# Attention preparation on the vector engine (order of the value-bias add and the third bf16 part) and the final store to DRAM in pieces

A Trainium2 kernel in raw Bass, reviewed for correctness before it was run.

## The reference

~~~python
import numpy as np
import jax
import jax.numpy as jnp
def _softmax(x, axis=-1):
    return jax.nn.softmax(x, axis=axis)
def _gelu(x):
    return jax.nn.gelu(x, approximate=True)
def _silu(x):
    return jax.nn.silu(x)
def _sigmoid(x):
    return jax.nn.sigmoid(x)
def _layernorm(x, axis=-1, eps=1e-05):
    m = jnp.mean(x, axis=axis, keepdims=True)
    v = jnp.var(x, axis=axis, keepdims=True)
    return (x - m) / jnp.sqrt(v + eps)
def _scatter_add(tgt, idx, src, axis=0):
    return tgt.at[idx].add(src)
def _segment_sum(src, seg, n):
    return jax.ops.segment_sum(src, seg, n)
kernel_name = 'mk_macaron_d2_jaxref_r8_0b451f'
def setup_inputs(seed: int=0):
    np.random.seed(seed)
    _w = jnp.asarray
    def _L0_attn_setup():
        import jax, jax.numpy as jnp
        import numpy as np
        B, N, C = (4, 256, 128)
        H = 16
        D = C // H
        SCALE = D ** (-0.5)
        key = jax.random.key(seed)
        ks = jax.random.split(key, 5)
        x = jax.random.normal(ks[0], (B, N, C), dtype=jnp.float32)
        w_qkv = jax.random.normal(ks[1], (3 * C, C), dtype=jnp.float32) * C ** (-0.5)
        b_qkv = jax.random.normal(ks[2], (3 * C,), dtype=jnp.float32) * 0.02
        w_proj = jax.random.normal(ks[3], (C, C), dtype=jnp.float32) * C ** (-0.5)
        b_proj = jax.random.normal(ks[4], (C,), dtype=jnp.float32) * 0.02
        return {'x': x, 'w_qkv': w_qkv, 'b_qkv': b_qkv, 'w_proj': w_proj, 'b_proj': b_proj}
    _L0_attn_in = _L0_attn_setup()
    def _L0_ffn_setup():
        import jax, jax.numpy as jnp
        import numpy as np
        JITTER_EPS = 0.01
        NEG_INF = -jnp.inf
        def sparsemixer_eval(scores, jitter_eps):
            m1 = jnp.max(scores, axis=-1, keepdims=True)
            ind1 = jnp.argmax(scores, axis=-1)
            factor1 = jnp.maximum(jnp.abs(scores), m1)
            mask1 = jax.lax.stop_gradient((m1 - scores) / factor1 > 2.0 * jitter_eps)
            gates1 = jax.nn.softmax(jnp.where(mask1, NEG_INF, scores), axis=-1)
            mult1 = jnp.take_along_axis(gates1, ind1[:, None], axis=-1)[:, 0]
            E = scores.shape[-1]
            onehot1 = ind1[:, None] == jnp.arange(E)[None, :]
            masked_scores = jnp.where(onehot1, NEG_INF, scores)
            m2 = jnp.max(masked_scores, axis=-1, keepdims=True)
            ind2 = jnp.argmax(masked_scores, axis=-1)
            factor2 = jnp.maximum(jnp.abs(scores), m2)
            mask2 = jax.lax.stop_gradient((m2 - scores) / factor2 > 2.0 * jitter_eps)
            gates2 = jax.nn.softmax(jnp.where(mask2, NEG_INF, masked_scores), axis=-1)
            mult2 = jnp.take_along_axis(gates2, ind2[:, None], axis=-1)[:, 0]
            multiplier = jnp.stack([mult1, mult2], axis=-1)
            selected = jnp.stack([ind1, ind2], axis=-1)
            return (multiplier, selected)
        key = jax.random.key(seed)
        k0, k1, k2, k3, k4 = jax.random.split(key, 5)
        B, S, H, F, E = (2, 128, 128, 256, 8)
        scale = 0.02
        return {'hidden_states': jax.random.normal(k0, (B, S, H), dtype=jnp.float32), 'router_w': jax.random.normal(k1, (E, H), dtype=jnp.float32) * scale, 'w_gate': jax.random.normal(k2, (E, F, H), dtype=jnp.float32) * scale, 'w_up': jax.random.normal(k3, (E, F, H), dtype=jnp.float32) * scale, 'w_down': jax.random.normal(k4, (E, H, F), dtype=jnp.float32) * scale}
    _L0_ffn_in = _L0_ffn_setup()
    def _L1_attn_setup():
        import math
        import jax, jax.numpy as jnp
        import numpy as np
        D_MODEL = 128
        N_HEADS = 16
        HEAD_DIM = D_MODEL // N_HEADS
        B, L = (2, 256)
        EPS = 1e-05
        def _gammas():
            return jnp.array([1.0 - 2.0 ** (-5 - math.floor(8 * i / N_HEADS)) for i in range(N_HEADS)], dtype=jnp.float32)
        def _decay_mask(seq_len):
            idx = jnp.arange(seq_len)
            diff = idx[:, None] - idx[None, :]
            g = _gammas()[:, None, None]
            pow_ = g ** jnp.maximum(diff, 0).astype(jnp.float32)
            return jnp.where(diff >= 0, pow_, 0.0)
        key = jax.random.key(seed)
        ks = jax.random.split(key, 7)
        s = 1.0 / math.sqrt(D_MODEL)
        x = jax.random.normal(ks[0], (B, L, D_MODEL), dtype=jnp.float32)
        Wq = jax.random.normal(ks[1], (N_HEADS, D_MODEL, HEAD_DIM), dtype=jnp.float32) * s
        Wk = jax.random.normal(ks[2], (N_HEADS, D_MODEL, HEAD_DIM), dtype=jnp.float32) * s
        Wv = jax.random.normal(ks[3], (N_HEADS, D_MODEL, HEAD_DIM), dtype=jnp.float32) * s
        gn_weight = jnp.ones((D_MODEL,), dtype=jnp.float32)
        gn_bias = jnp.zeros((D_MODEL,), dtype=jnp.float32)
        Wout = jax.random.normal(ks[4], (D_MODEL, D_MODEL), dtype=jnp.float32) * s
        return {'x': x, 'Wq': Wq, 'Wk': Wk, 'Wv': Wv, 'gn_weight': gn_weight, 'gn_bias': gn_bias, 'Wout': Wout}
    _L1_attn_in = _L1_attn_setup()
    def _L1_ffn_setup():
        import jax, jax.numpy as jnp
        import numpy as np
        BLOCK = 16
        _GRID = jnp.array([0.0, 0.5, 1.0, 1.5, 2.0, 3.0, 4.0, 6.0], dtype=jnp.float32)
        _MID = jnp.array([0.25, 0.75, 1.25, 1.75, 2.5, 3.5, 5.0], dtype=jnp.float32)
        def fp4_quant_dequant(x):
            shape = x.shape
            xb = x.reshape(shape[:-1] + (shape[-1] // BLOCK, BLOCK))
            scale = jnp.max(jnp.abs(xb), axis=-1, keepdims=True) / 6.0
            scale = jnp.maximum(scale, jnp.float32(1e-12))
            xn = xb / scale
            idx = jnp.searchsorted(_MID, jnp.abs(xn))
            q = _GRID[idx] * jnp.sign(xn) * scale
            return q.reshape(shape)
        def fp4_linear(x, w):
            xq = fp4_quant_dequant(x)
            wq = fp4_quant_dequant(w)
            return jnp.einsum('bsk,nk->bsn', xq, wq)
        key = jax.random.key(seed)
        k1, k2, k3, k4 = jax.random.split(key, 4)
        H, I = (128, 352)
        x = jax.random.normal(k1, (4, 512, H), dtype=jnp.float32)
        w_gate = jax.random.normal(k2, (I, H), dtype=jnp.float32) * 0.02
        w_up = jax.random.normal(k3, (I, H), dtype=jnp.float32) * 0.02
        w_down = jax.random.normal(k4, (H, I), dtype=jnp.float32) * 0.02
        return {'x': x, 'w_gate': w_gate, 'w_up': w_up, 'w_down': w_down}
    _L1_ffn_in = _L1_ffn_setup()
    _d = {'L0_attn_x': _L0_attn_in['x'], 'L0_attn_w_qkv': _L0_attn_in['w_qkv'], 'L0_attn_b_qkv': _L0_attn_in['b_qkv'], 'L0_attn_w_proj': _L0_attn_in['w_proj'], 'L0_attn_b_proj': _L0_attn_in['b_proj'], 'L0_ffn_router_w': _L0_ffn_in['router_w'], 'L0_ffn_w_gate': _L0_ffn_in['w_gate'], 'L0_ffn_w_up': _L0_ffn_in['w_up'], 'L0_ffn_w_down': _L0_ffn_in['w_down'], 'L1_attn_Wq': _L1_attn_in['Wq'], 'L1_attn_Wk': _L1_attn_in['Wk'], 'L1_attn_Wv': _L1_attn_in['Wv'], 'L1_attn_gn_weight': _L1_attn_in['gn_weight'], 'L1_attn_gn_bias': _L1_attn_in['gn_bias'], 'L1_attn_Wout': _L1_attn_in['Wout'], 'L1_ffn_w_gate': _L1_ffn_in['w_gate'], 'L1_ffn_w_up': _L1_ffn_in['w_up'], 'L1_ffn_w_down': _L1_ffn_in['w_down']}
    _x0 = _d['L0_attn_x']
    _d['L0_attn_x'] = jax.random.normal(jax.random.fold_in(jax.random.key(seed), 1), (4, 1024, 128), dtype=_x0.dtype)
    del _x0
    return _d
def reference(L0_attn_x, L0_attn_w_qkv, L0_attn_b_qkv, L0_attn_w_proj, L0_attn_b_proj, L0_ffn_router_w, L0_ffn_w_gate, L0_ffn_w_up, L0_ffn_w_down, L1_attn_Wq, L1_attn_Wk, L1_attn_Wv, L1_attn_gn_weight, L1_attn_gn_bias, L1_attn_Wout, L1_ffn_w_gate, L1_ffn_w_up, L1_ffn_w_down):
    def _L0_attn_ref(x, w_qkv, b_qkv, w_proj, b_proj):
        import jax, jax.numpy as jnp
        import numpy as np
        B, N, C = (4, 256, 128)
        H = 16
        D = C // H
        SCALE = D ** (-0.5)
        b, n, c = x.shape
        qkv = (x @ w_qkv.T + b_qkv).reshape(b, n, 3, H, D).transpose(2, 0, 3, 1, 4)
        q, k, v = (qkv[0], qkv[1], qkv[2])
        attn = jnp.einsum('bhnd,bhmd->bhnm', q, k) * SCALE
        attn = jax.nn.softmax(attn, axis=-1)
        out = jnp.einsum('bhnm,bhmd->bhnd', attn, v)
        out = out.transpose(0, 2, 1, 3).reshape(b, n, c)
        return out @ w_proj.T + b_proj
    def _L0_ffn_ref(hidden_states, router_w, w_gate, w_up, w_down):
        import jax, jax.numpy as jnp
        import numpy as np
        JITTER_EPS = 0.01
        NEG_INF = -jnp.inf
        def sparsemixer_eval(scores, jitter_eps):
            m1 = jnp.max(scores, axis=-1, keepdims=True)
            ind1 = jnp.argmax(scores, axis=-1)
            factor1 = jnp.maximum(jnp.abs(scores), m1)
            mask1 = jax.lax.stop_gradient((m1 - scores) / factor1 > 2.0 * jitter_eps)
            gates1 = jax.nn.softmax(jnp.where(mask1, NEG_INF, scores), axis=-1)
            mult1 = jnp.take_along_axis(gates1, ind1[:, None], axis=-1)[:, 0]
            E = scores.shape[-1]
            onehot1 = ind1[:, None] == jnp.arange(E)[None, :]
            masked_scores = jnp.where(onehot1, NEG_INF, scores)
            m2 = jnp.max(masked_scores, axis=-1, keepdims=True)
            ind2 = jnp.argmax(masked_scores, axis=-1)
            factor2 = jnp.maximum(jnp.abs(scores), m2)
            mask2 = jax.lax.stop_gradient((m2 - scores) / factor2 > 2.0 * jitter_eps)
            gates2 = jax.nn.softmax(jnp.where(mask2, NEG_INF, masked_scores), axis=-1)
            mult2 = jnp.take_along_axis(gates2, ind2[:, None], axis=-1)[:, 0]
            multiplier = jnp.stack([mult1, mult2], axis=-1)
            selected = jnp.stack([ind1, ind2], axis=-1)
            return (multiplier, selected)
        B, S, H = hidden_states.shape
        E = router_w.shape[0]
        x = hidden_states.reshape(-1, H)
        T = x.shape[0]
        logits = x @ router_w.T
        routing_weights, selected = sparsemixer_eval(logits, JITTER_EPS)
        tok = jnp.arange(T)
        dense_w = jnp.zeros((T, E), dtype=x.dtype)
        dense_w = dense_w.at[tok, selected[:, 0]].add(routing_weights[:, 0])
        dense_w = dense_w.at[tok, selected[:, 1]].add(routing_weights[:, 1])
        out = jnp.zeros_like(x)
        for e in range(E):
            h = jax.nn.silu(x @ w_gate[e].T) * (x @ w_up[e].T)
            out = out + dense_w[:, e:e + 1] * (h @ w_down[e].T)
        return out.reshape(B, S, H)
    def _L1_attn_ref(x, Wq, Wk, Wv, gn_weight, gn_bias, Wout):
        import math
        import jax, jax.numpy as jnp
        import numpy as np
        D_MODEL = 128
        N_HEADS = 16
        HEAD_DIM = D_MODEL // N_HEADS
        B, L = (2, 256)
        EPS = 1e-05
        def _gammas():
            return jnp.array([1.0 - 2.0 ** (-5 - math.floor(8 * i / N_HEADS)) for i in range(N_HEADS)], dtype=jnp.float32)
        def _decay_mask(seq_len):
            idx = jnp.arange(seq_len)
            diff = idx[:, None] - idx[None, :]
            g = _gammas()[:, None, None]
            pow_ = g ** jnp.maximum(diff, 0).astype(jnp.float32)
            return jnp.where(diff >= 0, pow_, 0.0)
        Bq, Lq, _ = x.shape
        Q = jnp.einsum('bld,hde->bhle', x, Wq)
        K = jnp.einsum('bld,hde->bhle', x, Wk)
        V = jnp.einsum('bld,hde->bhle', x, Wv)
        Dm = _decay_mask(Lq)
        scores = jnp.einsum('bhle,bhme->bhlm', Q, K) * Dm[None] / math.sqrt(HEAD_DIM)
        out = jnp.einsum('bhlm,bhme->bhle', scores, V)
        combined = out.transpose(0, 2, 1, 3).reshape(Bq, Lq, D_MODEL)
        c = combined.transpose(0, 2, 1).reshape(Bq, N_HEADS, HEAD_DIM, Lq)
        mean = jnp.mean(c, axis=(2, 3), keepdims=True)
        var = jnp.var(c, axis=(2, 3), keepdims=True)
        c = (c - mean) / jnp.sqrt(var + EPS)
        c = c.reshape(Bq, D_MODEL, Lq)
        c = c * gn_weight[None, :, None] + gn_bias[None, :, None]
        combined = c.transpose(0, 2, 1)
        return combined @ Wout
    def _L1_ffn_ref(x, w_gate, w_up, w_down):
        import jax, jax.numpy as jnp
        import numpy as np
        BLOCK = 16
        _GRID = jnp.array([0.0, 0.5, 1.0, 1.5, 2.0, 3.0, 4.0, 6.0], dtype=jnp.float32)
        _MID = jnp.array([0.25, 0.75, 1.25, 1.75, 2.5, 3.5, 5.0], dtype=jnp.float32)
        def fp4_quant_dequant(x):
            shape = x.shape
            xb = x.reshape(shape[:-1] + (shape[-1] // BLOCK, BLOCK))
            scale = jnp.max(jnp.abs(xb), axis=-1, keepdims=True) / 6.0
            scale = jnp.maximum(scale, jnp.float32(1e-12))
            xn = xb / scale
            idx = jnp.searchsorted(_MID, jnp.abs(xn))
            q = _GRID[idx] * jnp.sign(xn) * scale
            return q.reshape(shape)
        def fp4_linear(x, w):
            xq = fp4_quant_dequant(x)
            wq = fp4_quant_dequant(w)
            return jnp.einsum('bsk,nk->bsn', xq, wq)
        gate = fp4_linear(x, w_gate)
        y = fp4_linear(x, w_up)
        h = jax.nn.silu(gate) * y
        return fp4_linear(h, w_down)
    x = L0_attn_x
    x = x + 0.5 * _L0_ffn_ref(_layernorm(x, axis=-1), L0_ffn_router_w, L0_ffn_w_gate, L0_ffn_w_up, L0_ffn_w_down)
    x = x + _L0_attn_ref(_layernorm(x, axis=-1), L0_attn_w_qkv, L0_attn_b_qkv, L0_attn_w_proj, L0_attn_b_proj)
    x = x + 0.5 * _L0_ffn_ref(_layernorm(x, axis=-1), L0_ffn_router_w, L0_ffn_w_gate, L0_ffn_w_up, L0_ffn_w_down)
    x = x + 0.5 * _L1_ffn_ref(_layernorm(x, axis=-1), L1_ffn_w_gate, L1_ffn_w_up, L1_ffn_w_down)
    x = x + _L1_attn_ref(_layernorm(x, axis=-1), L1_attn_Wq, L1_attn_Wk, L1_attn_Wv, L1_attn_gn_weight, L1_attn_gn_bias, L1_attn_Wout)
    x = x + 0.5 * _L1_ffn_ref(_layernorm(x, axis=-1), L1_ffn_w_gate, L1_ffn_w_up, L1_ffn_w_down)
    return x
_drawn_inputs = setup_inputs
def setup_inputs(seed=0):
    import zlib
    import numpy as np
    out = dict(_drawn_inputs(seed))
    spreads = {'L1_attn_gn_weight': (1.0, 0.2), 'L1_attn_gn_bias': (0.0, 0.1)}
    factors = {'L0_ffn_router_w': 5.029,
     'L0_ffn_w_gate': 4.395,
     'L0_ffn_w_up': 4.369,
     'L0_ffn_w_down': 4.375,
     'L1_ffn_w_gate': 7.592,
     'L1_ffn_w_up': 7.432,
     'L1_ffn_w_down': 7.437}
    for name, (base, spread) in spreads.items():
        noise = np.random.default_rng([zlib.crc32(name.encode()), seed]).standard_normal(out[name].shape)
        drawn = base * np.exp(spread * noise) if base else spread * noise
        out[name] = jnp.asarray(drawn.astype(out[name].dtype))
    for name, factor in factors.items():
        out[name] = (out[name] * factor).astype(out[name].dtype)
    return out
~~~

## The kernel before

This version passed the check below.

Parts that the change does not touch are left out, as marked.

~~~python
import concourse.bass as bass
from concourse import mybir
from contextlib import ExitStack
F32 = mybir.dt.float32
F32R = mybir.dt.float32r
BF16 = mybir.dt.bfloat16
I32 = mybir.dt.int32
ALU = mybir.AluOpType
ACT = mybir.ActivationFunctionType
AX = mybir.AxisListType
P = 128
BATCH, SEQ, C = 4, 1024, 128
TOKENS = BATCH * SEQ
TILES = TOKENS // P
GT = 4
GROUPS = TILES // GT
GW = GT * P
BANK = 512
EXPERTS, FFN = 8, 256
FCH = FFN // P
LN_EPS = 1e-5
JITTER = 2.0 * 0.01
MASKED = -1.0e30
HEADS, HD = 16, 8
BT = SEQ // P
ATT_SCALE = HD ** -0.5
PARTS = 3
PAIRS = PARTS * PARTS * HD
JH = 4
HG = HEADS // JH
AG = BATCH * HG
SLOTS = 3
INNER, FB = 352, 16
NB_C, NB_I = C // FB, INNER // FB
CHUNKS = [(lo, min(P, INNER - lo)) for lo in range(0, INNER, P)]
GU_TILES = -(-2 * INNER // P)
# ... lines 37 to 45 left out
def stage_sems(ctx, nc, name, sems):
    return {s: ctx.enter_context(nc.semaphore(f"{name}_{s}")) for s in sems.split()}
def macaron(nc, a, out):
    ctx = ExitStack()
    with ctx:
        def sb(name, shape, dt=F32):
            return ctx.enter_context(nc.sbuf_tensor(name, shape, dt))
# ... lines 53 to 60 left out
        ident = sb("ident", [P, P])
        xn = sb("xn", [P, 2, GW])
        PS = ctx.enter_context(nc.psum_tensor("PS", [P, 8 * BANK], F32))
        def bank(n, count=1):
# ... lines 65 to 71 left out
        rank = sb("rank", [P, TILES, EXPERTS])
        xT_hi = sb("xT_hi", [P, 2 * GW], F32R)
        xT_lo = sb("xT_lo", [P, 2 * GW], F32R)
        plane = sb("plane", [P, TOKENS])
        xT, V = plane, plane[:, :].rearrange("p (t c) -> p t c", c=C)
# ... lines 77 to 85 left out
        O = shared[:, :].rearrange("p (t g c) -> p t g c", t=TILES, g=HG)
        probs = sb("probs", [P, 2, JH, GW])
        wg_raw, wu_raw = (probs[:, k, :, :].rearrange("p j w -> p (j w)") for k in range(2))
        qkf = probs[:, 0, :, :].rearrange("p (u k) w -> p u k w", u=2)
# ... lines 90 to 111 left out
        wguT = sb("wguT", [P, 2 * INNER])
        wdT = sb("wdT", [P, len(CHUNKS), C])
        HW = GT * INNER
        fxn, xq, xqT, tcode, tstep = (carve(GW) for _ in range(5))
        hraw, ft1, ft2, hq = (carve(HW) for _ in range(4))
        hcode, hstep = ft1, ft2
        hqT = carve(len(CHUNKS) * GW).rearrange("p (c w) -> p c w", c=len(CHUNKS))
        tmax, tscale = carve(GT * NB_C), carve(GT * NB_C)
        amax, fscale = carve(GT * NB_I), carve(GT * NB_I)
# ... lines 121 to 143 left out
        gn = sb("gn", [P, 2])
        ld = stage_sems(ctx, nc, "ld", "fp4 ret wret x_first x_half x_rest w wd small ident half att ones ident_b whi wlo stored")
        ln = stage_sems(ctx, nc, "ln", "stats link rstd")
        moe = {n: stage_sems(ctx, nc, f"moe{n}", "xn xT_ps xTf xT hi lo logit_ps logits shifted exped gu silu0 silu h y x_acc")
               for n in (0, 2)}
        att = stage_sems(ctx, nc, "att", "xn xT_ps xTf qk_ps qkf_half qkv qkf rest1 part2 parts V to_dram0 to_dram1 loaded filled read neg_step "
                    "neg_p neg_rows scoredT exped pad Vg pv evac rec on oT_ps oT proj biased added")
        fw = stage_sems(ctx, nc, "fw", "zero q t_ps t")
        ffn = stage_sems(ctx, nc, "ffn", "link t_inv t_over t_exp t_step t_code xq xT_ps xT gu silu0 silu h "
                    "h_inv h_over h_exp h_step h_code hq hT_ps hT y added")
        ret = stage_sems(ctx, nc, "ret", "step xn xT_ps xT proj pj masked vm scoreT decayed state o_ps o update moments "
                    "averaged gvar grstd cn y added")
        dve_step = ctx.enter_context(nc.semaphore("dve_step"))
        split = nc.dram_tensor("split", (2, PARTS, BATCH, C, SEQ), BF16, kind="Internal").ap()
        block = ctx.enter_context(nc.Block())
        E_LAST = GROUPS * EXPERTS
# ... lines 160 to 162 left out
        def more(g, ahead=1):
            return not isinstance(g, int) or g + ahead < GROUPS
        def later(g, first):
            return not isinstance(g, int) or g >= first
        def rolled(eng, turn):
            turn(0, 0)
# ... lines 169 to 178 left out
        LN_LINKS = 6
# ... lines 180 to 204 left out
        def moe_pe(pe, n):
# ... lines 206 to 223 left out
            def gate_up(g, e, ready):
                for f in range(FCH):
# ... lines 226 to 228 left out
                    for lhs_hi, lhs_lo, b in ((wg_hi, wg_lo, f), (wu_hi, wu_lo, 2 + f)):
                        hi, lo = (t[:, bass.ds(g % 2 * GW, GW)] for t in (xT_hi, xT_lo))
                        pe.matmul(bank(b), lhs_hi[:, w], hi, start=True, stop=False)
                        pe.matmul(bank(b), lhs_hi[:, w], lo, start=False, stop=False)
# ... lines 233 to 262 left out
        def moe_act(act, n):
            s = moe[n]
            def copy(g, u):
                act.wait_ge(s["xT_ps"], g + 1)
                wait(act, s["logit_ps"], g - 1)
                act.activation(xTf[:, u, :], bank(6 + u), ACT.Copy).then_inc(s["xTf"], 1)
                act.activation(xT[:, bass.ds(g * GW, GW)], bank(6 + u), ACT.Copy).then_inc(s["xT"], 1)
            rolled(act, copy)
            if n == 0:
# ... lines 272 to 277 left out
            def high(g):
                act.wait_ge(s["xT"], g + 1)
                act.activation(xT_hi[:, bass.ds(g % 2 * GW, GW)], xT[:, bass.ds(g * GW, GW)], ACT.Copy).then_inc(s["hi"], 1)
            def group(g, last_group):
                for e in range(EXPERTS):
# ... lines 283 to 296 left out
        def moe_pool(pool, n):
# ... lines 298 to 304 left out
            def low(g):
                pool.wait_ge(s["hi"], g + 1)
                pool.tensor_tensor(xT_lo[:, bass.ds(g % 2 * GW, GW)], xT[:, bass.ds(g * GW, GW)],
                                   xT_hi[:, bass.ds(g % 2 * GW, GW)].bitcast(F32), ALU.subtract).then_inc(s["lo"], 1)
            low(0)
            low(1)
# ... lines 311 to 317 left out
            if n == 2:
                q_over_scale(pool, quantisers(ffn)[0], 0)
            ln_finish(pool, n + 1, GROUPS - 2)
            ln_finish(pool, n + 1, GROUPS - 1)
# ... lines 322 to 353 left out
        def moe_dve(dve, chain, n, beside=iter(())):
# ... lines 355 to 375 left out
            def add(g, e):
# ... lines 377 to 383 left out
                last.then_inc(s["x_acc"], 1)
                if e == 0 and later(g, 1):
                    ln_stats(dve, g - 1)
            def group(g, last_group):
# ... lines 388 to 403 left out
        STEPS = 2 * BT
        NS = JH * BT
        LEAD = 4
        LEAD_TILES = 2 * LEAD
        OUT_STEP, NEG_STEP = 2, STEPS - LEAD + 1
        USES = []
# ... lines 410 to 413 left out
        PLACE = {use: place for place, use in enumerate(USES)}
        PER_TURN = len(USES)
# ... lines 416 to 432 left out
            def transposes(g, u):
                pe.wait_ge(s["xn"], g + 1)
                wait(pe, s["xTf"], g - 1)
                for j in range(GT):
                    last = pe.transpose(bank(6 + u)[:, j * P:(j + 1) * P], xn[:, u, j * P:(j + 1) * P], ident[:, :])
                last.then_inc(s["xT_ps"], 1)
            def project(g, u):
                if more(g):
                    transposes(g + 1, 1 - u)
                pe.wait_ge(s["xTf"], g + 1)
                wait(pe, s["qkf"], g - 1)
                wait(pe, s["V"], g - 1)
                for k in range(2):
                    pe.matmul(bank(2 * k + u), wqkv[:, k * C:(k + 1) * C], xTf[:, u, :], start=True, stop=True
                              ).then_inc(s["qk_ps"], 1)
                for j in range(GT):
                    last = pe.matmul(bank(4 + u)[:, j * P:(j + 1) * P], xTf[:, u, j * P:(j + 1) * P],
                                     wqkv[:, 2 * C:3 * C], start=True, stop=True)
                last.then_inc(s["qkv"], 1)
            transposes(0, 0)
            rolled(pe, project)
        def att_prep_act(act):
            s = att
            def copy(g, u):
                act.wait_ge(s["xT_ps"], g + 1)
                wait(act, s["qkv"], g - 1)
                act.activation(xTf[:, u, :], bank(6 + u), ACT.Copy).then_inc(s["xTf"], 1)
            def second(g, u):
                act.wait_ge(s["rest1"], g + 1)
                act.activation(parts[:, u, 1, :, :], rest[:, u, :, :], ACT.Copy).then_inc(s["part2"], 1)
            def turn(g, u):
                if more(g):
                    copy(g + 1, 1 - u)
                wait(act, s["parts"], g - 1)
                for k in range(2):
                    act.wait_ge(s["qk_ps"], 2 * g + k + 1)
                    act.activation(qkf[:, u, k, :], bank(2 * k + u), ACT.Identity, bias=b_qk[:, k:k + 1]).then_inc(s["qkf_half"], 1)
                if later(g, 1):
                    second(g - 1, 1 - u)
                act.wait_ge(s["qkf_half"], 2 * (g + 1))
                wait(act, s[f"to_dram{u}"], 16 * (g - u))
                act.activation(parts[:, u, 0, :, :], qkf[:, u, :, :], ACT.Copy).then_inc(s["qkf"], 1)
            copy(0, 0)
            rolled(act, turn)
            second(GROUPS - 1, 1)
        def att_prep_pool(pool):
            s = att
            def turn(g, u):
                pool.wait_ge(s["qkf"], g + 1)
                wait(pool, s["parts"], g - 1)
                pool.tensor_tensor(rest[:, u, :, :], qkf[:, u, :, :], parts[:, u, 0, :, :],
                                   ALU.subtract).then_inc(s["rest1"], 1)
            rolled(pool, turn)
        def att_prep_dve(dve):
            s = att
            def tokens(g, u):
                wait(dve, s["xT_ps"], g - 1)
                normalise(dve, xn[:, u, :], 1, g, s["xn"])
            def third(g, u):
                dve.wait_ge(s["part2"], g + 1)
                dve.tensor_tensor(parts[:, u, 2, :, :], rest[:, u, :, :], parts[:, u, 1, :, :],
                                  ALU.subtract).then_inc(s["parts"], 1)
            def turn(g, u):
                if more(g, 2):
                    tokens(g + 2, u)
                if later(g, 1):
                    third(g - 1, 1 - u)
                dve.wait_ge(s["qkv"], g + 1)
                dve.tensor_tensor(V[:, bass.ds(g * GT, GT), :], bank(4 + u).rearrange("p (t c) -> p t c", c=C),
                                  b_v[:, :].unsqueeze(1).to_broadcast([P, GT, C]), ALU.add).then_inc(s["V"], 1)
            tokens(0, 0)
            tokens(1, 1)
            rolled(dve, turn)
            third(GROUPS - 1, 1)
        def att_prep_sp(sp):
            s = att
            def turn(b, u):
                sp.wait_ge(s["parts"], 2 * b + u + 1)
                for k in range(2):
                    sp.dma_start(split[k, :, bass.ds(b, 1), :, u * GW:(u + 1) * GW].rearrange("i o c w -> (o c) i w"),
                                 parts[:, u, :, k, :]).then_inc(s[f"to_dram{u}"], 16)
            assert SEQ == 2 * GW
            turn(0, 0)
            turn(0, 1)
            with sp.Fori(1, BATCH - 1) as b:
                turn(b, 0)
                turn(b, 1)
            for u in range(2):
                sp.wait_ge(s[f"to_dram{u}"], 32)
            sp.wait_ge(ld["ones"], 1)
            att_load(sp, 0)
            turn(BATCH - 1, 0)
            turn(BATCH - 1, 1)
        def att_load(sp, i):
            slot, b, hg = i % SLOTS, i // HG, i % HG
            rows = PARTS * HD
            for n in range(PARTS):
                at = slice(n * rows, (n + 1) * rows)
                group = bass.ds(hg * JH * HD, JH * HD)
                q = split[0, n, bass.ds(b, 1), group, :].rearrange("o (d j) w -> (o d) (j w)", j=JH)
                sp.dma_start(qk[at, bass.ds(slot, 1), 0, :, :].rearrange("r o j w -> r (o j w)"),
                             q.unsqueeze(0).to_broadcast([PARTS, HD, JH * SEQ])).then_inc(att["loaded"], 16)
                k = split[1, :, bass.ds(b, 1), group, :].rearrange("i o (d j) w -> i (o d) (j w)", j=JH)
                sp.dma_start(qk[at, bass.ds(slot, 1), 1, :, :].rearrange("r o j w -> r (o j w)"), k).then_inc(att["loaded"], 16)
        LOADS = 2 * PARTS * 16
        def att_sp(sp):
            s = att
            for u in range(2):
                sp.wait_ge(s[f"to_dram{u}"], 32 * BATCH)
            def turn(i, more):
                sp.wait_ge(s["loaded"], LOADS * (i + 1))
                if more:
                    wait(sp, s["exped"], 64 * (i - 1))
                    att_load(sp, i + 1)
                sp.wait_ge(s["read"], use_number(i, "negT") + 1)
                for part in range(PARTS):
                    row = PAIRS + part
                    sp.dma_start(qk[row:row + 1, bass.ds(i % SLOTS, 1), 0, :, :].rearrange("r o j (t w) -> r (o j t) w", w=P),
                                 negT[part * NS:(part + 1) * NS, :]).then_inc(s["neg_rows"], 16)
            turn(0, True)
            turn(1, True)
            with sp.Fori(2, AG - 1) as i:
                turn(i, True)
            turn(AG - 1, False)
        def att_pe(pe):
            s = att
            pe.wait_ge(s["V"], GROUPS)
            def score(number, b, group, m):
                j, t, slot = m // BT, m % BT, group % SLOTS
                wait(pe, s["read"], number - 1)
                q = qk[0:PAIRS, bass.ds(slot, 1), 0, j, t * P:(t + 1) * P].rearrange("r o w -> r (o w)")
                for half in range(2):
                    k = qk[0:PAIRS, bass.ds(slot, 1), 1, j, half * GW:(half + 1) * GW].rearrange("r o w -> r (o w)")
                    last = pe.matmul(bank(b + half), q, k, start=True, stop=True)
                last.then_inc(s["filled"], 1)
            def scoreT(r, n, j):
                kt, half, slot = n // 2, n % 2, r % SLOTS
                wait(pe, s["exped"], 64 * r + 4 * n + j - 1)
                k = qk[0:PAIRS + PARTS, bass.ds(slot, 1), 1, j, kt * P:(kt + 1) * P].rearrange("r o w -> r (o w)")
                q = qk[0:PAIRS + PARTS, bass.ds(slot, 1), 0, j, half * GW:(half + 1) * GW].rearrange("r o w -> r (o w)")
                pe.matmul(bank(4 + j % 2), k, q, start=True, stop=True).then_inc(s["scoredT"], 1)
            def values(r, n):
# ... lines 575 to 583 left out
                last.then_inc(s["pv"], 1)
            def turn(i, first, second, third):
                def tile(m):
                    if m < NS:
# ... lines 588 to 592 left out
                for n in range(STEPS):
# ... lines 594 to 596 left out
                    if second:
                        scoreT(i - 1, n, 0)
                        scoreT(i - 1, n, 1)
                    if first and n == NEG_STEP:
                        b = use_bank(i, "negT")
                        pe.wait_ge(s["neg_p"], i + 1)
                        pe.wait_ge(s["read"], use_number(i, "negT") - 1)
                        pe.transpose(bank(b)[0:PARTS * NS, 0:P // 2].bitcast(BF16),
                                     neg_p[:, :, :].rearrange("p i n -> p (i n)"), ident_b[:, :]).then_inc(s["filled"], 1)
                    if first:
                        tile(m)
                    if second:
                        scoreT(i - 1, n, 2)
                    if first:
                        tile(m + 1)
                    if second:
                        scoreT(i - 1, n, 3)
                    if second and n > 0:
                        values(i - 1, n - 1)
                    if third and n == 0:
                        values(i - 2, STEPS - 1)
                    if third and n == OUT_STEP:
                        b = use_bank(i, "OT")
                        pe.wait_ge(s["evac"], 2 * (i - 1))
# ... lines 621 to 634 left out
        def att_act(act):
# ... lines 636 to 643 left out
            def evacuate(i, half):
                act.wait_ge(s["pv"], STEPS * (i - 2) + STEPS - 1 + half)
                if half == 0:
                    act.wait_ge(s["filled"], use_number(i - 1, "OT") + 1)
                act.activation(OTs[:, half * GW:(half + 1) * GW], bank(6 + half), ACT.Copy).then_inc(s["evac"], 1)
            def turn(i, second, third):
                for n in range(STEPS):
                    if second:
                        exps(i - 1, n, (0, 1))
                    if third and n < 2:
                        evacuate(i, n)
                    if second:
# ... lines 656 to 660 left out
        def att_dve(dve, chain):
# ... lines 662 to 682 left out
            def rows(i):
                dve.wait_ge(s["filled"], use_number(i, "negT") + 1)
                wait(dve, s["neg_rows"], 48 * i)
                dve.tensor_copy(negT[:, :], bank(use_bank(i, "negT"))[0:PARTS * NS, 0:P // 2].bitcast(BF16)
                                ).then_inc(s["read"], 1)
            def turn(i, first, third):
                for use in USES:
                    if use == "OT":
                        if third:
                            output(i - 2, i)
                    elif use == "negT":
                        if first:
                            rows(i)
                    elif first and (use < NS or not isinstance(i, int) or i + 1 < AG):
                        maximum(use_number(i, use), use_bank(i, use), use % NS)
                        if use == NS - 1:
# ... lines 699 to 725 left out
        def att_proj_pe(pe):
# ... lines 727 to 733 left out
            def project(g, u):
                if more(g):
                    transposes(g + 1, 1 - u)
                pe.wait_ge(s["oT"], g + 1)
                wait(pe, s["added"], g - 1)
                for j in range(GT):
                    last = pe.matmul(bank(4 + u)[:, j * P:(j + 1) * P], oT[:, u, j * P:(j + 1) * P], wproj[:, :],
# ... lines 741 to 744 left out
        def att_proj_act(act):
            s = att
            def outputs(g, u):
                act.activation(xn[:, u, :], shared[:, bass.ds(g * GW, GW)], ACT.Copy).then_inc(s["on"], 1)
            def turn(g, u):
                act.wait_ge(s["oT_ps"], g + 1)
# ... lines 751 to 758 left out
        def att_proj_dve(dve):
            s = att
            biased = probs[:, 1, 0, :]
            def turn(g, u):
                dve.wait_ge(s["proj"], g + 1)
                wait(dve, s["added"], g)
                dve.tensor_tensor(biased.rearrange("p (t c) -> p t c", c=C), bank(4 + u).rearrange("p (t c) -> p t c", c=C),
                                  b_proj[:, :].unsqueeze(1).to_broadcast([P, GT, C]), ALU.add).then_inc(s["biased"], 1)
                if later(g, 1):
                    ln_stats(dve, g - 1)
                dve.wait_ge(s["biased"], g + 1)
                xs = x[:, bass.ds(g * GT, GT), :].rearrange("p t c -> p (t c)")
                dve.tensor_tensor(xs, biased, xs, ALU.add).then_inc(s["added"], 1)
            rolled(dve, turn)
            dve.wait_ge(s["added"], GROUPS)
            ln_stats(dve, GROUPS - 1)
        MAGIC = 1.5 * 2.0 ** 22
        DOWN = 1.0 - 2.0 ** -22
# ... lines 777 to 867 left out
        T_LINKS, H_LINKS = 1 + 3 + 1, 3 + 1
# ... lines 869 to 877 left out
        def ffn_tokens(dve, n, link, g):
            s = ffn
            c0 = done_groups(n)
            tq, uq = quantisers(s)
# ... lines 882 to 889 left out
        def ffn_first(dve, n, link):
# ... lines 891 to 893 left out
            yield
            q_exponent(dve, quantisers(ffn)[0], done_groups(n))
            yield
        def ffn_dve(dve, link, n):
            s = ffn
            c0 = done_groups(n)
            tq, uq = quantisers(s)
# ... lines 901 to 905 left out
            def add(g):
                dve.wait_ge(s["y"], c0 + g + 1)
                wait(dve, s["added"], c0 + g)
                xs = x[:, bass.ds(g * GT, GT), :].rearrange("p t c -> p (t c)")
                dve.tensor_tensor(xs, bank(7), xs, ALU.add).then_inc(s["added"], 1)
            def turn(g):
                link.turn(T_LINKS + (c0 + g) * (T_LINKS + H_LINKS) - (1 if later(g, 1) else 0))
                if more(g):
                    ffn_tokens(dve, n, link, g + 1)
                if later(g, 1):
                    q_exponent(dve, uq, c0 + g - 1)
                hidden(g, (0, 1))
                if later(g, 1):
                    q_push(dve, link, uq, c0 + g - 1)
                    q_pull(dve, uq)
# ... lines 921 to 923 left out
                if more(g):
                    q_push(dve, link, tq, c0 + g + 1)
                    q_pull(dve, tq)
                if later(g, 2):
                    add(g - 2)
                if n == 3 and later(g, 3):
                    ln_stats(dve, g - 3)
                dve.wait_ge(s["h"], (c0 + g + 1) * GT)
# ... lines 932 to 937 left out
            if n == 3:
                ln_stats(dve, GROUPS - 3)
            dve.wait_ge(s["added"], c0 + GROUPS - 1)
            q_push(dve, link, uq, c0 + GROUPS - 1)
            q_pull(dve, uq)
            if n == 3:
                ln_stats(dve, GROUPS - 2)
            add(GROUPS - 1)
            dve.wait_ge(s["added"], c0 + GROUPS)
            if n == 3:
                ln_stats(dve, GROUPS - 1)
        def ffn_pool(pool, n):
            s = ffn
            c0 = done_groups(n)
            tq, uq = quantisers(s)
            def turn(g):
                if more(g):
                    q_over_scale(pool, tq, c0 + g + 1)
                if later(g, 1):
                    wait(pool, s["hT_ps"], 3 * (c0 + g - 1))
                    q_times_scale(pool, uq, c0 + g - 1)
# ... lines 959 to 961 left out
                q_over_scale(pool, uq, c0 + g)
                if n == 3 and later(g, 3):
                    ln_finish(pool, 4, g - 3)
            if n == 5:
# ... lines 966 to 975 left out
        def ffn_act(act, n):
            s = ffn
            c0 = done_groups(n)
            tq, uq = quantisers(s)
# ... lines 980 to 993 left out
            def turn(g):
                silu(g, (0, 1))
                if later(g, 1):
                    q_rounding_step(act, uq, c0 + g - 1)
                silu(g, (2, 3))
                if more(g):
                    q_rounding_step(act, tq, c0 + g + 1)
                if later(g, 1):
                    hiddenT(g - 1, 0)
                if more(g):
                    tokensT(g + 1)
                if later(g, 1):
                    hiddenT(g - 1, 1)
                    hiddenT(g - 1, 2)
# ... lines 1008 to 1012 left out
            q_rounding_step(act, uq, c0 + GROUPS - 1)
            for c in range(len(CHUNKS)):
                hiddenT(GROUPS - 1, c)
        def ffn_pe(pe, n):
            s = ffn
            c0 = done_groups(n)
            def tokens(g):
                pe.wait_ge(s["xq"], c0 + g + 1)
                wait(pe, s["added"], c0 + g - 2)
                wait(pe, s["hT"], 3 * (c0 + g - 2))
                for j in range(GT):
# ... lines 1024 to 1032 left out
            def hiddenT(r, c, tokens_before):
# ... lines 1034 to 1036 left out
                if c == 2:
                    wait(pe, s["added"], c0 + r)
                    if tokens_before:
                        pe.wait_ge(s["xT"], c0 + r + 3)
# ... lines 1041 to 1044 left out
            def down(r):
                pe.wait_ge(s["hT"], 3 * (c0 + r + 1))
                wait(pe, s["added"], c0 + r)
                for j in range(GT):
                    for c, (lo, w) in enumerate(CHUNKS):
                        last = pe.matmul(bank(7)[:, j * P:(j + 1) * P], hqT[0:w, c, j * P:(j + 1) * P], wdT[0:w, c, :],
                                         start=(c == 0), stop=(c == len(CHUNKS) - 1))
                last.then_inc(s["y"], 1)
            def turn(g):
                for j in range(GT - 1):
                    gate_up(g, j)
                if later(g, 2):
                    down(g - 2)
                gate_up(g, GT - 1)
                if later(g, 1):
                    hiddenT(g - 1, 0, more(g))
                if more(g):
                    tokens(g + 1)
                if later(g, 1):
                    hiddenT(g - 1, 1, more(g))
                    hiddenT(g - 1, 2, more(g))
            tokens(0)
            peeled(pe, turn)
            down(GROUPS - 2)
            for c in range(len(CHUNKS)):
                hiddenT(GROUPS - 1, c, False)
            down(GROUPS - 1)
        Y_CHUNKS = range(3, 7)
        STATES = BT - 1
        NORM_LINKS, STATE_LINKS = 9, BT - 2
        RET_ADDED = (BATCH - 1) * len(Y_CHUNKS) + 2
        CHUNKS_ALL = BATCH * BT
# ... lines 1077 to 1183 left out
        def ret_dve(dve, chain):
# ... lines 1185 to 1199 left out
            def group_moments(b):
                dve.wait_ge(s["o"], (b + 1) * BT)
                dve.wait_ge(s["o_ps"], (b + 1) * BT)
                for half in range(2):
                    last = dve.bn_stats(rst[:, 2 * half:2 * half + 2, :].rearrange("p a k -> p (a k)"),
                                        ro[:, bass.ds(outputs_of(b) + half * GW, GW)])
                own(last)
                own(dve.tensor_tensor(gm[:, :], rst[:, :, 1], rst[:, :, 1], ALU.mult))
# ... lines 1208 to 1223 left out
            def batch(b, beside, final):
                own.turn(b * STATE_LINKS + ((b - 1) * NORM_LINKS if beside else 0))
                for c in range(BT):
# ... lines 1227 to 1232 left out
                    if beside and c == BT - 1:
                        dve.wait_ge(s["added"], len(Y_CHUNKS) * b)
                    for g in range(HG):
                        dve.wait_ge(s["scoreT"], HG * k + g + 1)
                        dve.tensor_tensor(pd[:, g, :, :].rearrange("p j l -> p (j l)"), bank(g), k_decay[:, g * GW:(g + 1) * GW],
                                          ALU.mult).then_inc(s["decayed"], 1)
                    if not (final and c == BT - 1):
# ... lines 1240 to 1247 left out
                    if c == 0:
                        dve.tensor_tensor(state[:, :], bank(7)[:, 0:P], k_blk, ALU.mult).then_inc(s["state"], 1)
                        continue
                    own(dve.tensor_tensor(rtmp[:, :], bank(7)[:, 0:P], k_blk, ALU.mult))
                    if beside and c == 1:
                        group_variance(b - 1)
                    if beside and c in Y_CHUNKS:
                        at = c - Y_CHUNKS[0]
                        if at == 2:
                            dve.wait_ge(s["added"], len(Y_CHUNKS) * (b - 1) + at)
                        xs = x[:, bass.ds((b - 1) * BT + 2 * at, 2), :].rearrange("p t c -> p (t c)")
                        dve.tensor_tensor(xs, bank(7)[:, P:3 * P], xs, ALU.add).then_inc(s["added"], 1)
                        if at == 2:
                            ln_stats(dve, (b - 1) * 2)
                    dve.wait_ge(s["o_ps"], k + 1)
                    dve.scalar_tensor_tensor(state[:, :], state[:, :], k_g128, rtmp[:, :], ALU.mult,
                                             ALU.add).then_inc(s["state"], 1)
                    if beside and c == 2:
                        group_affine(b - 1)
            dve.wait_ge(ln["rstd"], 4 * GROUPS + 1)
            dve.wait_ge(ld["ret"], 32)
            norm(0, 0)
            norm(1, 1)
            masks(0, 0)
            batches(dve, batch)
            b = BATCH - 1
            group_moments(b)
            dve.wait_ge(s["averaged"], 1)
            group_variance(b)
            group_affine(b)
            for half in range(2):
                dve.wait_ge(s["y"], half + 1)
                xs = x[:, bass.ds(b * BT + half * GT, GT), :].rearrange("p t c -> p (t c)")
                dve.tensor_tensor(xs, bank(2 * half), xs, ALU.add).then_inc(s["added"], 1)
            dve.wait_ge(s["added"], RET_ADDED)
            for half in range(2):
                ln_stats(dve, b * 2 + half)
        @block.sync
        def _(sp):
            for name, lo, hi in (("x_first", 0, GT), ("x_half", GT, TILES // 2), ("x_rest", TILES // 2, TILES)):
                sp.dma_start(x[:, lo:hi, :], a["x"][lo * P:hi * P, :].rearrange("(t p) c -> p t c", p=P)).then_inc(ld[name], 16)
            sp.dma_start(ident[:, :], a["ident"]).then_inc(ld["ident"], 16)
            sp.dma_start(wr[:, :], a["router"]).then_inc(ld["small"], 16)
            sp.dma_start(rank[:, :, :], a["rank"]).then_inc(ld["small"], 16)
            sp.dma_start(wg_raw, a["w_gate"]).then_inc(ld["w"], 16)
            sp.dma_start(wu_raw, a["w_up"]).then_inc(ld["w"], 16)
            sp.dma_start(wd[:, :, :], a["w_down"]).then_inc(ld["wd"], 16)
            sp.dma_start(wqkv[:, :], a["w_qkv"]).then_inc(ld["att"], 16)
            sp.dma_start(wproj[:, :], a["w_proj"]).then_inc(ld["att"], 16)
            sp.dma_start(b_qk[:, :], a["b_qk"]).then_inc(ld["att"], 16)
            sp.dma_start(b_v[:, :], a["b_v"]).then_inc(ld["att"], 16)
            sp.dma_start(b_proj[:, :], a["b_proj"]).then_inc(ld["att"], 16)
            att_prep_sp(sp)
            att_sp(sp)
            sp.wait_ge(att["added"], GROUPS)
            sp.wait_ge(fw["zero"], 1)
            full = (GU_TILES - 1) * P
            sp.dma_start(wgu_raw[:, 0:full].rearrange("p (t c) -> p t c", c=C),
                         a["w_gu"][0:full, :].rearrange("(t p) c -> p t c", p=P)).then_inc(ld["fp4"], 16)
            sp.dma_start(wgu_raw[0:2 * INNER - full, full:full + C], a["w_gu"][full:2 * INNER, :]).then_inc(ld["fp4"], 16)
            sp.dma_start(wdn_raw, a["w_dn"]).then_inc(ld["fp4"], 16)
            sp.dma_start(kconst[:, 0:at[0]], a["ret_const"]).then_inc(ld["ret"], 16)
            sp.dma_start(gn[:, :], a["gn"]).then_inc(ld["ret"], 16)
            sp.dma_start(wret[:, :], a["w_ret"]).then_inc(ld["wret"], 16)
            sp.dma_start(wout[:, :], a["w_out"]).then_inc(ld["wret"], 16)
            sp.wait_ge(ffn["added"], 2 * GROUPS)
            sp.dma_start(out.rearrange("(t p) c -> p t c", p=P), x[:, :, :]).then_inc(ld["stored"], 16)
            sp.wait_ge(ld["stored"], 16)
        @block.gpsimd
        def _(pool):
            pool.memset(neg_half[:, :], -0.5).then_inc(ld["half"], 1)
            pool.memset(neg_magic[:, :], -MAGIC).then_inc(ld["half"], 1)
            for tile, value in ((ln_half, 0.5), (ln_perc, 1.0 / C), (ln_eps, LN_EPS)):
                pool.memset(tile[:, :], value).then_inc(ld["half"], 1)
            pool.wait_ge(ld["half"], 5)
            moe_pool(pool, 0)
            pool.wait_ge(moe[0]["lo"], GROUPS)
            pool.wait_ge(ld["ident"], 16)
            pool.tensor_copy(ident_b[:, :], ident[:, :]).then_inc(ld["ident_b"], 1)
            att_prep_pool(pool)
            att_pool(pool)
            att_proj_pool(pool)
            moe_pool(pool, 2)
            ffn_pool(pool, 3)
            pool.wait_ge(ld["ret"], 32)
            ret_pool(pool)
            ffn_pool(pool, 5)
        @block.scalar
        def _(act):
            moe_act(act, 0)
            act.wait_ge(ld["att"], 80)
            att_prep_act(act)
            att_act(act)
            att_proj_act(act)
            moe_act(act, 2)
            fp4_weights_act(act)
            ffn_act(act, 3)
            ret_act(act)
            ffn_act(act, 5)
        @block.vector
        def _(dve):
            chain = Chain(dve, dve_step)
            dve.wait_ge(ld["x_first"], 16)
            ln_stats(dve, 0)
            for name, first, last in (("x_half", 1, GROUPS // 2), ("x_rest", GROUPS // 2, GROUPS)):
                dve.wait_ge(ld[name], 16)
                with dve.Fori(first, last) as g:
                    ln_stats(dve, g)
            dve.wait_ge(ld["small"], 32)
            moe_dve(dve, chain, 0)
            att_prep_dve(dve)
            att_dve(dve, chain)
            att_proj_dve(dve)
            dve.memset(wgu_raw[64:P, (GU_TILES - 1) * P:GU_TILES * P], 0.0).then_inc(fw["zero"], 1)
            link = Chain(dve, ffn["link"])
            def ahead():
                yield from fp4_weight_steps(dve, chain)
                yield from ffn_first(dve, 3, link)
            steps = ahead()
            moe_dve(dve, chain, 2, steps)
            for _ in steps:
                pass
            ffn_dve(dve, link, 3)
            ret_dve(dve, chain)
            for _ in ffn_first(dve, 5, link):
                pass
            ffn_dve(dve, link, 5)
        @block.tensor
        def _(pe):
            pe.wait_ge(ld["ident"], 16)
            pe.wait_ge(ld["small"], 32)
            moe_pe(pe, 0)
            pe.wait_ge(ld["att"], 80)
# ... lines 1381 to 1392 left out
def kernel(**inputs):
# ... lines 1394 to 1434 left out
    args = {k: nc.dram_tensor(f"in_{k}", v.shape, _mybir.dt.from_np(v.dtype), kind="ExternalInput").ap()
            for k, v in arrays.items()}
    out = nc.dram_tensor("out", (TOKENS, C), F32, kind="ExternalOutput").ap()
# ... lines 1438 to 1441 left out
~~~

## The change

In the attention preparation, the vector engine now adds the value bias of group g before it forms the third bf16 part of group g-1. The value banks are thus released to the tensor engine without waiting on the scalar and pool chain. The final store is cut into three pieces, each issued once the groups it covers have received their last residual add. Most of the output transfer then overlaps the last feed-forward stage.

~~~diff
--- before.py
+++ after.py
@@ -494,13 +494,13 @@
                                   ALU.subtract).then_inc(s["parts"], 1)
             def turn(g, u):
                 if more(g, 2):
                     tokens(g + 2, u)
-                if later(g, 1):
-                    third(g - 1, 1 - u)
                 dve.wait_ge(s["qkv"], g + 1)
                 dve.tensor_tensor(V[:, bass.ds(g * GT, GT), :], bank(4 + u).rearrange("p (t c) -> p t c", c=C),
                                   b_v[:, :].unsqueeze(1).to_broadcast([P, GT, C]), ALU.add).then_inc(s["V"], 1)
+                if later(g, 1):
+                    third(g - 1, 1 - u)
             tokens(0, 0)
             tokens(1, 1)
             rolled(dve, turn)
             third(GROUPS - 1, 1)
@@ -1309,11 +1309,14 @@
             sp.dma_start(kconst[:, 0:at[0]], a["ret_const"]).then_inc(ld["ret"], 16)
             sp.dma_start(gn[:, :], a["gn"]).then_inc(ld["ret"], 16)
             sp.dma_start(wret[:, :], a["w_ret"]).then_inc(ld["wret"], 16)
             sp.dma_start(wout[:, :], a["w_out"]).then_inc(ld["wret"], 16)
-            sp.wait_ge(ffn["added"], 2 * GROUPS)
-            sp.dma_start(out.rearrange("(t p) c -> p t c", p=P), x[:, :, :]).then_inc(ld["stored"], 16)
-            sp.wait_ge(ld["stored"], 16)
+            pieces = ((0, GROUPS - 4), (GROUPS - 4, GROUPS - 1), (GROUPS - 1, GROUPS))
+            for first, last in pieces:
+                sp.wait_ge(ffn["added"], GROUPS + last)
+                sp.dma_start(out[first * GW:last * GW, :].rearrange("(t p) c -> p t c", p=P),
+                             x[:, first * GT:last * GT, :]).then_inc(ld["stored"], 16)
+            sp.wait_ge(ld["stored"], 16 * len(pieces))
         @block.gpsimd
         def _(pool):
             pool.memset(neg_half[:, :], -0.5).then_inc(ld["half"], 1)
             pool.memset(neg_magic[:, :], -MAGIC).then_inc(ld["half"], 1)
~~~

## The check

The check is the build for the chip, then a run in the instruction-level simulator with its race detector on. The run must end, and the outputs must be finite and agree with the reference within bounds. The ways it can end:

A. it passes
B. a data race: two accesses to the same memory (SBUF, PSUM or DRAM) that nothing orders, a PSUM bank conflict among them
C. a semaphore race: a wait that different increments can meet, or an increment or clear that is not ordered with a wait and can change what the wait sees
D. deadlock or hang: instructions wait on each other for ever, whether the build finds the cycle, the simulator stops, or the run times out
E. NaN or inf turns up in an output or on the way
F. wrong values: finite, but they differ from the reference by more than the check allows
G. a read of memory that was never written or still holds another tile's data, or an access out of bounds
H. the build refuses the kernel: no space, an operand or instruction that the hardware rules do not allow, or a check of the builder such as low-precision accumulation
I. the chip stops the program with an error

## The review, before the run

**Final store.** `GROUPS` is 8. `ffn["added"]` rises by one per `add(g)`, eight in stage 3 and eight in stage 5. Each `add` first waits for the earlier count, so values 12, 15 and 16 mean that groups 0–3, 0–6 and 0–7 are final.
- The pieces cover rows 0:2048, 2048:3584 and 3584:4096, with tiles 0:16, 16:28 and 28:32. The shapes match and the union is complete.
- Later adds write other tiles of `x`, so the transfers in flight overlap no write.
- `ld["stored"]` reaches 3·16 = 48 and is waited on only at that total, so no partial count is trusted. Safe.

**Deadlock in the swapped turn.** V(g) waits for `qkv` ≥ g+1.
- That needs PE `project(g)`: `xn` for g+1 (written in DVE turn g-1), `xTf` ≥ g+1 (ACT turn g-1), `qkf` ≥ g-1 and `V` ≥ g-1.
- The `parts` count that ACT turn g-1 waits for is only ≥ g-2, and DVE turn g-2 has supplied that. There is no cycle.

**Buffers of `third`.** It still waits for `part2` ≥ g. The ACT `second(g-1)` behind that count follows the `to_dram` wait of turn g-1, so overwriting `parts[:, u, 2]` stays ordered after the old DMA. `tokens(g+2)` keeps its predecessors.

**`plane` as V over xT.** V(0) never had a `third` before it. It relies on `qkv`, hence on the PE having finished MoE 0, where it must wait for `lo`. Later groups can rely on the same route.

**What `V` used to imply.** Each V(g) with g ≥ 1 formerly followed the DVE wait `part2` ≥ g. A consumer of `V` may have relied on that. `project` does not: it has its own `wait(pe, s["qkf"], g - 1)` for banks 0–3. The other visible consumer is `att_pe`, which opens with `pe.wait_ge(s["V"], GROUPS)` and no wait on `qkf`. This is the place that deserves the least trust.

Its first scores write `bank(b + half)`. scoreT uses banks 4–5 and values use 6–7, so scores alternate between pairs 0/1 and 2/3. Scores 0 and 1 have no `read` wait. The last ACT readers of those banks are `act.activation(qkf[:, u, k, :], bank(2 * k + u), ...)`; group 7 (u = 1) reads banks 1 and 3.

- Before: `V` = 8 came after `third(6)`, which waited for `part2` ≥ 7. `second(6)` runs in ACT turn 7, after both group 7 bank reads. So `V` ≥ 8 also meant that banks 1 and 3 had been read.
- After: V(7) follows only `third(5)`, that is `part2` ≥ 6. `second(5)` is in ACT turn 6, after the reads of group 6 only.

Other routes to the PE:
- `project(7)` waited for `qkf` ≥ 6 and `xTf` ≥ 8. The copy for group 7 opens ACT turn 6. Neither covers turn 7.
- `att_load(sp, 0)` is issued before `turn(BATCH - 1, ...)`, with `parts` ≥ 6 as the largest wait so far. `loaded` ≥ 96 therefore again reaches only `third(5)`.
- `read` orders only from score 2 on.

Nothing visible orders the ACT reads of banks 1 and 3 against the first two score writes. The DMA latency probably keeps them apart in time, but a detector that follows semaphores would still report it. The Trainium skill's PSUM page also treats a TensorE write and a ScalarE read of one bank and quadrant at once as a collision. Only an omitted line of `att_pe`, or one between the two PE phases, could close this with a wait on `qkf` or `parts`.

**Numerics, shapes, build.** The arithmetic is unchanged. The DRAM slicing mirrors the input loads. No new memory is allocated.

Chances: A 0.25, B 0.67, C 0.02, D 0.02, E 0.005, F 0.015, G 0.01, H 0.01, I 0.00.

Forecast: B

## The result

The version failed with a data race.

~~~text
PsumBankConflict: PSUM bank conflict (core 0): PE WRITE(PS) and the earlier Activation READ(PS) both use PSUM bank 1, partitions 0-31, and nothing orders them: the earlier instruction is Activation instruction #193 and engine PE is only synchronized with Activation instructions through #191. Two engines may not access one 2048-byte PSUM bank within the same 32-partition quadrant at the same time, reads included and whether or not their bytes overlap (here partitions 0-127 on Activation and 0-127 on PE): the bank is one single-ported RAM per partition and the hardware does not arbitrate. On trn2 the NEFF runs to completion and NRT reports TRAINIUM_NC_ERROR_TYPE_PSUM_COLLISION (NRT_EXEC_COMPLETED_WITH_ERR, code 1004), a colliding read can return corrupted data and a colliding Activation or DVE write is mostly dropped; measured for every pairing of a PE write, an Activation read or write and a DVE read or write in one block, clean across quadrants and across banks. Order the two with a semaphore wait, or put them on different banks. (neuron-cc's scheduler fences such pairs, in a pass concourse does not run; Tile serializes the accesses to each PSUM bank.)
Prior Instruction I-1778 : ACT Activation wait:S[att_qk_ps]>=15 out=[dt.float32@probs_set+1024:[[4096, 128], [1, 512]]] in=[dt.float32@PS_set+512:[[4096, 128], [1, 512]], dt.float32@b_qk_set:[[2, 128], [1, 1]], 1, 0] func=ActivationFunctionType.Identity  update:S[att_qkf_half]++1
Current Instruction I-8667 :  PE Matmult out=[dt.float32@PS_set+512:[[4096, 128], [1, 512]]] in=[dt.bfloat16@qk_set+4608:[[24576, 72], [1, 512]], dt.bfloat16@qk_set:[[24576, 72], [1, 128]]] start_tensor_calc=True stop_tensor_calc=True tile_size=(128, 128) tile_position=(0, 0)  update:S[att_filled]++1
~~~

## The repair

A later version passed the same check. Against the failing version:

~~~diff
--- before.py
+++ after.py
@@ -551,18 +551,19 @@
                                  negT[part * NS:(part + 1) * NS, :]).then_inc(s["neg_rows"], 16)
             turn(0, True)
             turn(1, True)
             with sp.Fori(2, AG - 1) as i:
                 turn(i, True)
             turn(AG - 1, False)
         def att_pe(pe):
             s = att
             pe.wait_ge(s["V"], GROUPS)
+            pe.wait_ge(s["qkf_half"], 2 * GROUPS)
             def score(number, b, group, m):
                 j, t, slot = m // BT, m % BT, group % SLOTS
                 wait(pe, s["read"], number - 1)
                 q = qk[0:PAIRS, bass.ds(slot, 1), 0, j, t * P:(t + 1) * P].rearrange("r o w -> r (o w)")
                 for half in range(2):
                     k = qk[0:PAIRS, bass.ds(slot, 1), 1, j, half * GW:(half + 1) * GW].rearrange("r o w -> r (o w)")
                     last = pe.matmul(bank(b + half), q, k, start=True, stop=True)
                 last.then_inc(s["filled"], 1)
             def scoreT(r, n, j):
~~~

## Why

**The fault.** In `att_prep_dve`, `third(g - 1, 1 - u)` moved behind the value-bias add that increments `s["V"]`. The attention phase on the tensor engine opens with `pe.wait_ge(s["V"], GROUPS)`. That wait had been covering more than V.

**Who reads the bank.** The ACT instruction in the message waits for `att_qk_ps` >= 15. From `2 * g + k + 1`, that is g = 7, k = 0, so u = 1 and the input is `bank(2 * k + u)` = bank 1. Its output offset 1024 is `qkf[:, 1, 0, :]`.

**Who writes it.** The PE instruction has 72 rows (`PAIRS` = 3·3·8) and increments `att_filled`, so it comes from `score`. Its moving operand lies 512 elements past offset 4096 and its stationary operand starts at 0. With slot 0, j = 0 and t = 0, that is `half` = 1 of the first score, which writes `bank(b + half)` = bank 1.

**Before the change.** DVE turn 7 ran `third(6)` and then V(7). `third(6)` waits for `part2` >= 7, which ACT gives in `second(6)`. ACT turn 7 runs that after both group 7 bank reads. So `V` = 8 implied that banks 1 and 3 had been read.

**After the change.** V(7) runs before `third(6)`, and the last `third` ahead of it is `third(5)`. That one waits only for `part2` >= 6, from `second(5)` in ACT turn 6. The ACT order from there is:

1. `second(5)`
2. the copy of group 6 into `parts[:, u, 0, :, :]`
3. the group 7, k = 0 read of bank 1

If the tool numbers activations in execution order, these are #191, #192 and #193. This fits "only synchronized with Activation instructions through #191" and the earlier instruction being #193.

The visible alternatives do not reach further. `project(7)` waits for `qkf` >= 6. `att_load(sp, 0)` is issued after `parts` >= 6, which again leads back to `second(5)`.

**The repair.** One line does the work: `pe.wait_ge(s["qkf_half"], 2 * GROUPS)` at the head of `att_pe`. `qkf_half` is incremented by the bank reads themselves, twice per group, so 16 means that all sixteen reads are complete, those of banks 1 and 3 in group 7 included. This is a true ordering between last reader and next writer, not a way around the detector.

The wait adds no cycle. The group 7 reads need `qk_ps`, which PE has already incremented, `parts` from earlier groups and, through ACT program order, `rest1` and the `to_dram` counts of earlier batches; none of these chains passes through `att_pe`.

The repair leaves the swapped order in place, so the swap is sound once PE names its own dependency. The three-piece store is also unchanged in the passing version and has nothing to do with the fault.

**What is not settled.** Only bank 1 was reported. By the visible code, bank 3 (k = 1) had the same gap if the second score writes it, as the review inferred, but no run shows it separately. Whether the two accesses overlapped in time is not shown; the message says only that nothing orders them. Whether the reordering or the split store gained any time is not shown either.

## On a chip

Yes, if the timing falls badly: a score write landing with the ACT read would be a bank collision, and one landing before it would destroy group 7's query projection before it is copied out. The tool message and the Trainium skill's PSUM page both say that the hardware does not arbitrate, that the run ends with status 1004 and that a colliding read can return wrong data. How likely the overlap is on a chip is not run.

## The review in hindsight

The forecast was right, and the tool named the place that the review trusted least. The deciding step was to ask "What `V` used to imply" and to check each visible consumer of `V` against that. `project` had its own `qkf` wait, while `att_pe` opened on `V` alone. Counting `part2` then gave 7 before the change and 6 after it, one turn short of the group 7 reads. The named instructions agree: bank 1, group 7, first score.

One remark was not supported. The remark that "The DMA latency probably keeps them apart in time" was not worked out. The ACT copy just ahead of the group 7 reads itself waits on DMA completions, through `wait(act, s[f"to_dram{u}"], 16 * (g - u))`, so ACT can be held back by a transfer too. The code gives no bound on which side comes first.

## What to carry to other kernels

When an operation moves across another operation's semaphore increment, list every waiter on that semaphore and ask what else its count used to imply through program order. A phase that takes over PSUM banks should wait on counts that cover the last accesses of those banks by other engines, directly or through other engines; the increments attached to those accesses do so plainly, a neighbouring semaphore that happens to come later may not. Check the last group in particular: inside the loop a per-trip wait may cover the banks, while the first user in the next phase has only what its engine has waited for so far, directly or through other engines. The rule for PSUM is bank and quadrant, reads included.
